# A change to a kernel

A Trainium2 kernel in raw Bass. Each change is traced through the code before it is run; then its result is given, and at the end why.

## The inputs

From the reference program:

~~~python
kernel_name = 'mk_seq_preln_d1_jaxref_r8_125019'
_drawn_inputs = setup_inputs
def setup_inputs(seed: int=0):
    np.random.seed(seed)
    _w = jnp.asarray
    def _L0_attn_setup():
        import jax, jax.numpy as jnp
        import numpy as np
        B, S, HID = (1, 256, 512)
        NH, NKV = (32, 8)
        HD = HID // NH
        GROUPS = NH // NKV
        ROPE_THETA = 10000.0
        def _rope_cos_sin(seq_len, head_dim, dtype=jnp.float32):
            inv_freq = 1.0 / ROPE_THETA ** (jnp.arange(0, head_dim, 2, dtype=jnp.float32) / head_dim)
            t = jnp.arange(seq_len, dtype=jnp.float32)
            freqs = jnp.outer(t, inv_freq)
            emb = jnp.concatenate([freqs, freqs], axis=-1)
            return (jnp.cos(emb).astype(dtype), jnp.sin(emb).astype(dtype))
        def _rotate_half(x):
            x1, x2 = jnp.split(x, 2, axis=-1)
            return jnp.concatenate([-x2, x1], axis=-1)
        def _apply_rope(x, cos, sin):
            return x * cos[None, None] + _rotate_half(x) * sin[None, None]
        key = jax.random.key(seed)
        k1, k2, k3, k4, k5 = jax.random.split(key, 5)
        return {'hidden_states': jax.random.normal(k1, (B, S, HID), jnp.float32), 'Wq': jax.random.normal(k2, (NH * HD, HID), jnp.float32) * 0.02, 'Wk': jax.random.normal(k3, (NKV * HD, HID), jnp.float32) * 0.02, 'Wv': jax.random.normal(k4, (NKV * HD, HID), jnp.float32) * 0.02, 'Wo': jax.random.normal(k5, (HID, NH * HD), jnp.float32) * 0.02}
    _L0_attn_in = _L0_attn_setup()
    def _L0_ffn_setup():
        import jax, jax.numpy as jnp
        import numpy as np
        HIDDEN = 512
        INTER = 1376
        key = jax.random.key(seed)
        k0, k1, k2, k3 = jax.random.split(key, 4)
        scale_h = 1.0 / np.sqrt(HIDDEN)
        scale_i = 1.0 / np.sqrt(INTER)
        return {'x': jax.random.normal(k0, (4, 32, HIDDEN), dtype=jnp.float32), 'w_gate': jax.random.normal(k1, (INTER, HIDDEN), dtype=jnp.float32) * scale_h, 'w_up': jax.random.normal(k2, (INTER, HIDDEN), dtype=jnp.float32) * scale_h, 'w_down': jax.random.normal(k3, (HIDDEN, INTER), dtype=jnp.float32) * scale_i}
    _L0_ffn_in = _L0_ffn_setup()
    _d = {'L0_attn_hidden_states': _L0_attn_in['hidden_states'], 'L0_attn_Wq': _L0_attn_in['Wq'], 'L0_attn_Wk': _L0_attn_in['Wk'], 'L0_attn_Wv': _L0_attn_in['Wv'], 'L0_attn_Wo': _L0_attn_in['Wo'], 'L0_ffn_w_gate': _L0_ffn_in['w_gate'], 'L0_ffn_w_up': _L0_ffn_in['w_up'], 'L0_ffn_w_down': _L0_ffn_in['w_down']}
    _x0 = _d['L0_attn_hidden_states']
    _d['L0_attn_hidden_states'] = jax.random.normal(jax.random.fold_in(jax.random.key(seed), 1), (2, 1024, 512), dtype=_x0.dtype)
    del _x0
    return _d
def setup_inputs(seed=0):
    import zlib
    import numpy as np
    out = dict(_drawn_inputs(seed))
    spreads = {}
    factors = {'L0_attn_Wq': 8.0, 'L0_attn_Wk': 8.0, 'L0_attn_Wv': 2.691, 'L0_attn_Wo': 2.788}
    for name, (base, spread) in spreads.items():
        noise = np.random.default_rng([zlib.crc32(name.encode()), seed]).standard_normal(out[name].shape)
        drawn = base * np.exp(spread * noise) if base else spread * noise
        out[name] = jnp.asarray(drawn.astype(out[name].dtype))
    for name, factor in factors.items():
        out[name] = (out[name] * factor).astype(out[name].dtype)
    return out
~~~

## The kernel

This version passes the check below. Parts that the changes do not touch are left out, as marked.

~~~python
from contextlib import ExitStack
import concourse.bass as bass
from concourse import mybir
ALU = mybir.AluOpType
ACT = mybir.ActivationFunctionType
F32 = mybir.dt.float32
F32R = mybir.dt.float32r
BF16 = mybir.dt.bfloat16
P = 128
HID = 512
KT = HID // P
BATCH, SEQ = 2, 1024
TOK = BATCH * SEQ
TT = TOK // P
ST = SEQ // P
NH, NKV = 32, 8
HD = HID // NH
GH = NH // NKV
QROWS, KROWS = NH * HD, NKV * HD
QK = QROWS + KROWS
QKV = QK + KROWS
QKT = QK // P
NG = BATCH * NKV
PARTS = 3
# ... lines 25 to 28 left out
CT = 4
CW = CT * P
EPS = 1e-5
SCALE = HD ** -0.5
NEG = -3.0e38
def wait(engine, sem, value):
    if not (isinstance(value, int) and value <= 0):
        engine.wait_ge(sem, value)
def wait_apart(engine, sem, value, passed):
    if not (isinstance(value, int) and value <= 0):
        engine.wait_ge(sem, value)
        if not isinstance(value, int):
            engine.sem_inc(passed, 1)
# ... lines 42 to 54 left out
def exists(t):
    return not isinstance(t, int) or 0 <= t < TT
def earlier(t, s):
    return t // 2 if isinstance(t, int) else (t - s) // 2
class Between:
    def __init__(self, nc, ctx):
        self.nc, self.ctx = nc, ctx
    def sb(self, name, shape, dt):
        return self.ctx.enter_context(self.nc.sbuf_tensor(name, shape, dt))
    def sem(self, name):
        return self.ctx.enter_context(self.nc.semaphore(name))
class ForB(Between):
    SLOTS = 3
    LOADS = PARTS * (PARTS + 1) + 1
    def __init__(self, nc, ctx):
        super().__init__(nc, ctx)
        self.v_all = self.sb("v_all", [P, NG, ST, 2 * HD], F32)
        self.parts = self.sb("parts", [P, PARTS, QKT, TOK], BF16)
        self.q_stack = [self.sb(f"q_stack{s}", [P, GH, SEQ], BF16) for s in range(self.SLOTS)]
        self.k_stack = [self.sb(f"k_stack{s}", [P, SEQ], BF16) for s in range(self.SLOTS)]
        self.mask = self.sb("mask", [P, SEQ], BF16)
        self.future = self.sb("future", [P, P], BF16)
        self.ident = self.sb("ident", [P, P], BF16)
        self.v_here = [self.sb(f"v_here{s}", [P, ST, 2 * HD], F32) for s in range(self.SLOTS)]
        self.parts_out = [self.sem(f"parts_out{b}") for b in range(BATCH)]
        self.stack_in = [self.sem(f"stack_in{s}") for s in range(self.SLOTS)]
    def constants(self, pool, ones_set, mask_set, ident_set):
# ... lines 82 to 86 left out
        pool.affine_select(out=self.mask[:, SEQ - P:], in_=self.mask[:, SEQ - P:], compare_op=ALU.is_ge, fill=NEG,
# ... lines 88 to 93 left out
    def load(self, sp, n, slot, q_parts, k_parts):
        done = self.stack_in[slot]
        rows = 0
        for m in range(PARTS):
            for r in range(PARTS - m):
                sp.dma_start(self.q_stack[slot][rows:rows + HD, :, :],
                             q_parts[m, bass.ds(n * GH * HD, GH * HD), :].rearrange("(h d) t -> d h t", d=HD)
                             ).then_inc(done, 16)
                sp.dma_start(self.k_stack[slot][rows:rows + HD, :], k_parts[r, bass.ds(n * HD, HD), :]).then_inc(done, 16)
                rows += HD
# ... lines 104 to 132 stand in the diff
        self.up_hi = self.sb("up_hi", [P, 2 * KT, INTER], F32R)
        self.up_lo = self.sb("up_lo", [P, 2 * KT, INTER], F32R)
# ... lines 135 to 141 stand in the diff
            return ctx.enter_context(nc.sbuf_tensor(name, shape, dt))
        def ps(name, shape):
# ... lines 144 to 150 stand in the diff
        sin = sb("a_sin", [P, TT, HD], F32)
        ident = sb("a_ident", [P, P], F32)
        x_in = sb("a_x_in", [P, 2, HID], F32)
# ... lines 154 to 158 left out
        xn = sb("a_xn", [P, 2, HID], F32)
        xn_hi = sb("a_xn_hi", [P, 2, HID], F32R)
        xn_lo = sb("a_xn_lo", [P, 2, HID], F32R)
# ... lines 162 to 165 left out
        xt_ps = ps("a_xt_ps", [P, 2, HID])
# ... lines 167 to 200 left out
        def store(engine, b):
            for done in (part0_done, part1_done, part2_done):
                engine.wait_ge(done, ST * (b + 1))
            for m in range(PARTS):
                at = bass.ds(b * SEQ, SEQ)
                engine.dma_start(q_parts[m, b * QROWS:(b + 1) * QROWS, :].rearrange("(c p) t -> p c t", p=P),
                                 parts[:, m, 0:QROWS // P, at]).then_inc(parts_out[b], 16)
                engine.dma_start(k_parts[m, b * KROWS:(b + 1) * KROWS, :],
                                 parts[:, m, QROWS // P, at]).then_inc(parts_out[b], 16)
        @block.sync
        def _(sp):
            sp.dma_start(x_in[:, 0, :], x[0:P, :]).then_inc(x_loaded[0], 16)
            sp.dma_start(x_in[:, 1, :], x[P:2 * P, :]).then_inc(x_loaded[1], 16)
            for k in range(KT):
                wait(sp, w_lo_ready, k - 1)
                sp.dma_start(w_raw[:, k % 2, :], wqkv_t[k * P:(k + 1) * P, :]).then_inc(weights_in[k % 2], 16)
            for b in range(BATCH):
                sp.dma_start(cos[:, b * ST:(b + 1) * ST, :], cos_t.rearrange("(t p) d -> p t d", p=P)).then_inc(tables_in, 16)
                sp.dma_start(sin[:, b * ST:(b + 1) * ST, :], sin_t.rearrange("(t p) d -> p t d", p=P)).then_inc(tables_in, 16)
            def load(t, s):
                sp.wait_ge(xn_done, t - 1)
                sp.dma_start(x_in[:, s, :], x[tok(t), :]).then_inc(x_loaded[s], 16)
# ... lines 223 to 231 left out
            sp.wait_ge(v_done, ST)
# ... lines 233 to 258 left out
        def _(act):
# ... lines 260 to 263 left out
            def hi(t, s):
                act.wait_ge(xt_done, t + 1)
                wait(act, qkv_done, t - 1)
                act.activation(xn_hi[:, s, :], xt_ps[:, s, :], ACT.Copy).then_inc(xn_hi_done, 1)
            def values(t, s):
                act.wait_ge(sin_done, 2 * t + 2)
                src = qkv_ps[:, s, QK:QKV].rearrange("p (g d) -> p g d", d=HD)
                act.activation(v_all[:, bass.ds(group_row(t), NKV), tile_of(t), 0:HD], src, ACT.Copy).then_inc(v_done, 1)
# ... lines 272 to 275 left out
            def first_parts(t, s):
                act.wait_ge(rt_done, t + 1)
                act.activation(parts[:, 0, :, tok(t)], rt_ps[:, 0:QK].rearrange("p (c t) -> p c t", c=QKT),
                               ACT.Copy).then_inc(part0_done, 1)
            def second_part(t, s):
                act.wait_ge(rest_done, t + 1)
                act.activation(parts[:, 1, :, tok(t)], rest[:, s, :].rearrange("p (c t) -> p c t", c=QKT),
                               ACT.Copy).then_inc(part1_done, 1)
            def step(t, s):
# ... lines 285 to 290 left out
                if isinstance(t, int) and t == -2:
                    for k in range(KT):
                        act.wait_ge(weights_in[k % 2], 16 * (k // 2 + 1))
                        act.activation(w_hi[:, k, :], w_raw[:, k % 2, :], ACT.Copy).then_inc(w_hi_ready, 1)
# ... lines 295 to 302 left out
        def _(dve):
# ... lines 304 to 314 left out
            def normalise(t, s):
                dve.wait_ge(std_done, t + 1)
                dve.reciprocal(rstd[:, s, :], std[:, s, :]).then_inc(rstd_done, 1)
                dve.wait_ge(rstd_done, t + 1)
                wait(dve, xt_done, t - 1)
                dve.tensor_scalar(xn[:, s, :], x_in[:, s, :], mean_var[:, s, 0:1], rstd[:, s, :],
                                  ALU.subtract, ALU.mult).then_inc(xn_done, 1)
# ... lines 322 to 325 left out
            def rotate(t, s):
# ... lines 327 to 330 left out
                dve.tensor_tensor(by_cos[:, s, :].rearrange("p (h d) -> p h d", d=HD), heads,
                                  cos[:, bass.ds(t, 1), :].to_broadcast([P, n, HD]),
                                  ALU.mult).then_inc(cos_done, 1)
                to = by_sin[:, s, :].rearrange("p (h d) -> p h d", d=HD)
                half = HD // 2
                for a, b in ((0, half), (half, 0)):
                    dve.tensor_tensor(to[:, :, a:a + half], heads[:, :, b:b + half],
                                      sin[:, bass.ds(t, 1), a:a + half].to_broadcast([P, n, half]),
                                      ALU.mult).then_inc(sin_done, 1)
# ... lines 340 to 367 left out
        def _(pe):
# ... lines 369 to 394 left out
            def step(t, s):
                if exists(t + 1):
                    x_transposes(t + 1, 1 - s)
                if exists(t - 2):
                    r_transposes(t - 2, s)
                if exists(t):
                    if isinstance(t, int) and t == 0:
                        pe.wait_ge(w_lo_ready, KT)
# ... lines 403 to 405 left out
def phase_b(nc, q_parts, k_parts, for_b, wo_t, for_c, o_vals, o_sums, recips):
    UNITS = GH * ST
    AHEAD = 6
    TURN = 2
    SLOTS, LOADS = for_b.SLOTS, for_b.LOADS
    HALF = SEQ // 2
    CHUNKS = [(hf, j) for hf in range(2) for j in range((hf + 1) * ST // 2)]
    NC = len(CHUNKS)
# ... lines 414 to 420 stand in the diff
            self.n, self.slot, self.turn = SLOTS * p + k, k % SLOTS, p + k // SLOTS
        def next(self, by=1):
            return At(self.p, self.k + by)
        def has(self, by=1):
            return not isinstance(self.n, int) or self.n + by < NG
    def start_of(c):
        hf, j = CHUNKS[c]
        q0 = max(hf * HALF, j * P)
        return q0, (hf + 1) * HALF - q0
    def unit_of(u):
        return ST - 1 - u // GH, u % GH
    def banks_of(u):
        wide = unit_of(u)[0] >= ST // 2
# ... lines 434 to 440 left out
    def plan():
        events = [("u", 1, u) for u in range(AHEAD, UNITS)]
        events += [("u", 2, u) for u in range(TURN)] + [("t", 1, 0)] + [("u", 2, u) for u in range(TURN, AHEAD)]
        cost = [P * (unit_of(u)[0] + 1) + 90 if kind == "u" else P for kind, _, u in events]
        work = [start_of(c)[1] + 100 for c in range(NC) for _ in range(GH)]
        out, e, done, made = [], 0, 0, 0
        for wk in work:
            made += wk
            here = []
            while e < len(events) and (done + cost[e] / 2) * sum(work) <= made * sum(cost):
                here.append(events[e])
                done += cost[e]
                e += 1
            out.append(here)
        out[-1] += events[e:]
# ... lines 456 to 461 stand in the diff
            for k in range(1, SLOTS + 1):
                step(At(p, k))
        for n in range(NG - 3, NG):
            step(At(n // SLOTS, n % SLOTS))
    with ExitStack() as ctx:
        def sb(name, shape, dt):
            return ctx.enter_context(nc.sbuf_tensor(name, shape, dt))
        def ps(name, shape, dt=F32):
            return ctx.enter_context(nc.psum_tensor(name, shape, dt))
        def sem(name):
            return ctx.enter_context(nc.semaphore(name))
# ... lines 473 to 480 stand in the diff
        maxima = sb("b_maxima", [P, SLOTS, UNITS], F32)
# ... lines 482 to 488 stand in the diff
        turn_ps = max_ps[0:PARTS * UNITS, 0:P // 2].bitcast(BF16)
        scores_max = sem("b_scores_max")
        max_read = sem("b_max_read")
        neg_done = sem("b_neg_done")
        turned = sem("b_turned")
        turn_copied = sem("b_turn_copied")
        neg_in = sem("b_neg_in")
        scores_exp = sem("b_scores_exp")
# ... lines 497 to 511 stand in the diff
        def _(sp):
            def neg_rows(g):
                sp.wait_ge(turn_copied, g.n + 1)
# ... lines 515 to 554 stand in the diff
                mx, rs, ng = maxima[:, g.slot, :], max_rest, neg_max
                base = SPLIT * g.n
                pool.wait_ge(max_read, UNITS * (g.n + 1))
                wait_apart(pool, turned, g.n, pool_passed)
                pool.tensor_scalar(ng[:, 0, :], mx, -1.0, None, ALU.mult).then_inc(neg_done, 1)
# ... lines 560 to 562 left out
                pool.tensor_scalar(ng[:, 1, :], rs[:, 0, :], -1.0, None, ALU.mult).then_inc(neg_done, 1)
                wait_apart(pool, neg_done, base + 3, pool_passed)
                pool.tensor_tensor(rs[:, 1, :], rs[:, 0, :], ng[:, 1, :], ALU.add).then_inc(neg_done, 1)
                wait_apart(pool, neg_done, base + 4, pool_passed)
                pool.tensor_scalar(ng[:, 2, :], rs[:, 1, :], -1.0, None, ALU.mult).then_inc(neg_done, 1)
            split(At(0, 0))
# ... lines 569 to 574 stand in the diff
        @block.scalar
        def _(act):
            def copy_turn(g):
                act.wait_ge(turned, g.n + 1)
                wait(act, neg_in, 16 * PARTS * g.n)
# ... lines 580 to 587 stand in the diff
                    for h in range(GH):
                        i = c * GH + h
                        act.wait_ge(scores_exp, GH * NC * g.n + i + 1)
                        if h == 0:
                            wait(act, pv_done, NC * g.n + c - PRING + 1)
                        if i == TURN_AT and g.has(1):
                            copy_turn(g.next(1))
                        act.activation(probs[:, c % PRING, h, 0:w], exp_ps[:, i % ERING, 0:w], ACT.Exp,
                                       scale=SCALE).then_inc(exp_done, 1)
                    if c == 1 and not (isinstance(g.n, int) and g.n == 0):
                        copy_o(g.next(-1), 1)
                    if c == ST // 2 + 1:
                        copy_o(g, 0)
            copy_turn(At(0, 0))
            over_groups(act, step)
            copy_o(At(0, NG - 1), 1)
        @block.vector
        def _(dve):
            def unit(g, u):
                i, h = unit_of(u)
                w = P * (i + 1)
                b0 = HALF * banks_of(u)[0]
                dve.wait_ge(scores_max, UNITS * g.n + u + 1)
                wait_apart(dve, max_read, UNITS * g.n + u - 3, dve_passed)
                dve.tensor_tensor_reduce(masked[:, u % 4, 0:w], max_ps[:, b0:b0 + w], mask[:, SEQ - w:], 1.0, NEG,
                                         ALU.add, ALU.max, maxima[:, g.slot, h * ST + i:h * ST + i + 1]).then_inc(max_read, 1)
            for u in range(UNITS):
                unit(At(0, 0), u)
# ... lines 616 to 625 stand in the diff
            over_groups(dve, step)
        @block.tensor
        def _(pe):
            def stacked(g):
                pe.wait_ge(stack_in[g.slot], 16 * LOADS * (g.turn + 1))
            def max_scores(g, u):
# ... lines 632 to 638 left out
                b0 = HALF * banks_of(u)[0]
                for k0 in range(0, w, HALF):
                    n = min(HALF, w - k0)
                    mm = pe.matmul(max_ps[:, b0 + k0:b0 + k0 + n], q_stack[g.slot][0:STACK, h, i * P:(i + 1) * P],
# ... lines 643 to 649 left out
            def exp_scores(g, c, h):
                hf, j = CHUNKS[c]
# ... lines 652 to 655 left out
                wait(pe, exp_done, GH * NC * g.n + i - ERING + 1)
# ... lines 657 to 661 left out
            def times_values(g, c):
                hf, j = CHUNKS[c]
                q0, w = start_of(c)
                pe.wait_ge(exp_done, GH * (NC * g.n + c + 1))
                if j == 0:
                    wait(pe, o_copied, 2 * g.n + hf)
# ... lines 668 to 696 left out
def split_weights(pool, pieces, loaded, hi_ready, lo_ready):
    def load(k):
        wait(pool, lo_ready, k - 1)
        pool.dma_start(pieces[k][1], pieces[k][0]).then_inc(loaded[k % 2], 16)
    load(0)
    for k, (_, raw, hi, lo) in enumerate(pieces):
        if k + 1 < len(pieces):
            load(k + 1)
        pool.wait_ge(loaded[k % 2], 16 * (k // 2 + 1))
# ... lines 706 to 708 left out
def phase_c(nc, x, o_vals, o_sums, recips, x1, xn_t, wgu_t, for_c, for_d):
    XRING = 4
    with ExitStack() as ctx:
        def sb(name, shape, dt):
            return ctx.enter_context(nc.sbuf_tensor(name, shape, dt))
        def ps(name, shape):
# ... lines 715 to 729 stand in the diff
        stats = sb("c_stats", [P, 2, 6], F32)
        mean_var = sb("c_mean_var", [P, 2, 2], F32)
        std = sb("c_std", [P, 2, 1], F32)
        rstd = sb("c_rstd", [P, 2, 1], F32)
        xn = sb("c_xn", [P, 2, HID], F32)
        xt_sb = sb("c_xt_sb", [P, 2, HID], F32)
        y_ps = ps("c_y_ps", [P, 2, HID])
        xt_ps = ps("c_xt_ps", [P, 2, HID])
        x_loaded = [sem(f"c_x_loaded{s}") for s in range(2)]
# ... lines 739 to 751 stand in the diff
        x1_done = sem("c_x1_done")
        stats_done = sem("c_stats_done")
        var_done = sem("c_var_done")
# ... lines 755 to 763 left out
        sp_passed = sem("c_sp_passed")
        block = ctx.enter_context(nc.Block())
        def tok(t):
            return bass.ds(t * P, P)
        def twice(s, t):
            return 16 * (t // 2 + 1) if isinstance(t, int) else 8 * (t - s) + 16
        def is_last(t, by=0):
# ... lines 771 to 783 stand in the diff
            def load_piece(t):
                q = piece(t)
                wait_apart(sp, up_lo_ready, t - 2, sp_passed)
                wait_apart(sp, up_loaded, 8 * t, sp_passed)
                sp.dma_start(flat(up_raw, q % 2), wgu_t[bass.ds(q * P, P), :]).then_inc(up_loaded, 16)
            def step(t, s):
                if exists(t + 2):
                    if not isinstance(t, int) or t >= 0:
                        load_o(t + 2, s)
# ... lines 793 to 804 stand in the diff
                    sp.dma_start(for_d.xn_raw[:, :, :], xn_t[:, 0:CW].rearrange("(k p) t -> p k t", p=P)).then_inc(xn_loaded, 16)
            over_tiles(sp, step)
            for s in range(2):
                sp.wait_ge(x1_stored[s], 8 * TT)
                sp.wait_ge(xt_stored[s], 8 * TT)
        @block.gpsimd
# ... lines 811 to 829 stand in the diff
        @block.scalar
# ... lines 831 to 839 stand in the diff
                act.activation(flat(up_hi, q), flat(up_raw, q % 2), ACT.Copy).then_inc(up_hi_ready, 2)
            def std_of(t, s):
                act.wait_ge(var_done, t + 1)
                wait(act, rstd_done, t - 1)
                act.activation(std[:, s, :], mean_var[:, s, 1:2], ACT.Sqrt, bias=eps[:, :]).then_inc(std_done, 1)
            def out(t, s):
                act.wait_ge(xt_done, t + 1)
                if isinstance(t, int):
# ... lines 848 to 850 left out
                act.activation(xt_sb[:, s, :], xt_ps[:, s, :], ACT.Copy).then_inc(xt_copied, 1)
# ... lines 852 to 854 left out
            def store_xt(t, s):
                act.wait_ge(xt_copied, t + 1)
                act.dma_start(xn_t[:, tok(t)].rearrange("(k p) t -> p k t", p=P),
                              xt_sb[:, s, :].rearrange("p (k t) -> p k t", k=KT)).then_inc(xt_stored[s], 16)
            def step(t, s):
                if exists(t + 1):
                    hi(t + 1, 1 - s)
                if exists(t - 2):
                    out(t - 2, s)
                if exists(t - 1):
                    std_of(t - 1, 1 - s)
                    store_x1(t - 1, 1 - s)
                if exists(t - 2):
                    store_xt(t - 2, s)
                if s == 0 and exists(t):
                    piece_hi(t)
                if is_last(t, 1):
                    act.wait_ge(xn_loaded, 16)
                    for k in range(KT):
                        act.activation(for_d.xn_hi[:, 0, k, :], for_d.xn_raw[:, k, :], ACT.Copy).then_inc(xn_hi_done, 1)
            over_tiles(act, step)
        @block.vector
        def _(dve):
# ... lines 878 to 884 stand in the diff
                dve.wait_ge(x_loaded[s], twice(s, t))
                if isinstance(t, int):
                    wait(dve, x1_stored[s], 16 * (t // 2))
# ... lines 888 to 898 left out
            def normalise(t, s):
                dve.wait_ge(std_done, t + 1)
                dve.reciprocal(rstd[:, s, :], std[:, s, :]).then_inc(rstd_done, 1)
                dve.wait_ge(rstd_done, t + 1)
                wait(dve, xt_done, t - 1)
                dve.tensor_scalar(xn[:, s, :], x1_sb[:, s, :], mean_var[:, s, 0:1], rstd[:, s, :],
                                  ALU.subtract, ALU.mult).then_inc(xn_done, 1)
            def step(t, s):
                if exists(t - 1):
                    residual(t - 1, 1 - s)
                    first_moments(t - 1, 1 - s)
                    moments(t - 1, 1 - s)
                if exists(t + 1):
                    lo(t + 1, 1 - s)
# ... lines 913 to 920 stand in the diff
                dve.tensor_tensor(for_d.xn_lo[:, 0, k, :], for_d.xn_raw[:, k, :], for_d.xn_hi[:, 0, k, :].bitcast(F32),
                                  ALU.subtract).then_inc(xn_lo_done, 1)
        @block.tensor
        def _(pe):
            def products(t, s):
                pe.wait_ge(attn_lo_done, t + 1)
                wait(pe, x1_done, t - 1)
                n = 0
                for k in range(KT):
                    for a, w in ((attn_hi, w_hi), (attn_hi, w_lo), (attn_lo, w_hi)):
                        mm = pe.matmul(y_ps[:, s, :], a[:, s, k, :], w[:, k, :], start=(n == 0), stop=(n == 3 * KT - 1))
# ... lines 932 to 939 left out
            def step(t, s):
                if exists(t - 2):
                    x_transposes(t - 2, s)
                if exists(t):
# ... lines 944 to 946 left out
def phase_d(nc, wd_t, x1, xn_t, out, for_d, from_c):
    NCH = TT // CT
    SPLIT_AT = 4
    def rows(i):
        return min(P, INTER - i * P)
    with ExitStack() as ctx:
        def sb(name, shape, dt):
            return ctx.enter_context(nc.sbuf_tensor(name, shape, dt))
        def ps(name, shape):
            return ctx.enter_context(nc.psum_tensor(name, shape, F32))
        def sem(name):
            return ctx.enter_context(nc.semaphore(name))
# ... lines 959 to 970 stand in the diff
        wd_loaded = [sem(f"d_wd_loaded{s}") for s in range(2)]
        wd_hi_ready = sem("d_wd_hi_ready")
        wd_lo_ready = sem("d_wd_lo_ready")
# ... lines 974 to 992 left out
        def is_first(c):
            return isinstance(c, int) and c == 0
        def has_next(c):
            return not isinstance(c, int) or c + 1 < NCH
        def slot(tensor, c, k):
# ... lines 998 to 1003 left out
        def _(sp):
            def load_xn(c):
                wait(sp, xn_lo_done, KT * (c - 1))
                sp.dma_start(xn_raw[:, :, :], xn_t[:, bass.ds(c * CW, CW)].rearrange("(k p) t -> p k t", p=P)).then_inc(xn_in, 16)
            def load_x1(c):
                wait(sp, out_stored, 16 * CT * c)
                sp.dma_start(y_sb[:, :, :], x1[bass.ds(c * CW, CW), :].rearrange("(a p) n -> p a n", p=P)).then_inc(x1_loaded, 16)
            def store(c):
                for a in range(CT):
                    sp.wait_ge(out_done, CT * c + a + 1)
                    sp.dma_start(out[bass.ds(c * CW + a * P, P), :], y_sb[:, a, :]).then_inc(out_stored, 16)
# ... lines 1015 to 1029 left out
        def _(act):
            def split_xn(c, k):
                act.wait_ge(xn_in, 16 * c)
                wait(act, u_done, IT * (c - 1))
                act.activation(slot(xn_hi, c, k), xn_raw[:, k, :], ACT.Copy).then_inc(xn_hi_done, 1)
            def silu(c, i):
# ... lines 1036 to 1039 left out
                act.activation(gate[0:r, i % 2, :], g_ps[0:r, i % 2, :], ACT.Silu).then_inc(gate_done, 1)
            def hi(c, i):
# ... lines 1042 to 1045 left out
                act.activation(h_hi[0:r, i % 2, :], prod[0:r, :], ACT.Copy).then_inc(h_hi_done, 1)
# ... lines 1047 to 1058 left out
        def _(dve):
            def split_xn(c, k):
                dve.wait_ge(xn_hi_done, KT * (c - 1) + k + 1)
# ... lines 1062 to 1064 left out
            def product(c, i):
# ... lines 1066 to 1070 left out
                dve.tensor_tensor(prod[0:r, :], u_ps[0:r, i % 2, :], gate[0:r, i % 2, :], ALU.mult).then_inc(prod_done, 1)
# ... lines 1072 to 1094 left out
        def _(pe):
            def up(c, i, w, bank, done):
                r = rows(i)
                n = 0
                for k in range(KT):
                    cols = slice(i * P, i * P + r)
                    if i == 0:
                        wait(pe, xn_lo_done, 0 if is_first(c) else KT * (c - 1) + k + 1)
# ... lines 1103 to 1105 left out
                mm.then_inc(done, 1)
# ... lines 1107 to 1119 left out
            def chunk(c):
                for i in range(IT):
# ... lines 1122 to 1126 left out
                    elif not is_first(c):
                        down(c - 1, IT - 1)
            over_chunks(pe, chunk)
            down(NCH - 1, IT - 1)
def transformer_layer(nc, x, wqkv_t, wo_t, wgu_t, wd_t, cos_t, sin_t, out):
    q_parts = nc.dram_tensor("q_parts", [PARTS, BATCH * QROWS, SEQ], BF16, kind="Internal").ap()
# ... lines 1133 to 1146 stand in the diff
        phase_d(nc, wd_t, x1, xn_t, out, for_d, for_c)
def kernel(L0_attn_hidden_states, L0_attn_Wq, L0_attn_Wk, L0_attn_Wv, L0_attn_Wo, L0_ffn_w_gate, L0_ffn_w_up,
           L0_ffn_w_down):
# ... lines 1150 to 1152 left out
    inv_freq = (1.0 / np.float32(10000.0) ** (np.arange(0, HD, 2, dtype=np.float32) / np.float32(HD))).astype(np.float32)
    angle = np.outer(np.arange(SEQ, dtype=np.float32), inv_freq).astype(np.float32)
    cos_t = np.concatenate([np.cos(angle), np.cos(angle)], axis=1).astype(np.float32)
    sin_t = np.concatenate([-np.sin(angle), np.sin(angle)], axis=1).astype(np.float32)
    def turned(w):
        return np.ascontiguousarray(np.asarray(w).T)
    arrays = {
        "x": np.ascontiguousarray(np.asarray(L0_attn_hidden_states).reshape(TOK, HID)),
        "wqkv_t": turned(np.concatenate([np.asarray(L0_attn_Wq), np.asarray(L0_attn_Wk), np.asarray(L0_attn_Wv)], axis=0)),
# ... lines 1162 to 1174 left out
~~~

## The check

Each version is built for the chip and then run in the instruction-level simulator with its race detector on. The run must end, and the outputs must be finite and agree with the reference within bounds. A version can fail by a data race, a semaphore race, a deadlock, NaN or inf, wrong values, a read of memory that it has not written, or a refusal by the build. The simulator fills memory that was never written with NaN and refuses most reads of bytes that still belong to an earlier tile. The race detector takes semaphore waits and drains, with what follows from them, as order. Queue order serves between TensorE's matmuls and transposes, except in the row-tile case below; on another engine it does not order a compute instruction's write after an earlier compute instruction's read, whatever the distance. It also counts as data races, when nothing orders them, two engines on one PSUM bank and 32-partition quadrant, reads included; two matmuls from different row tiles of one tiling mode into one bank and quadrant; and two Pool instructions in which different Q7 cores both read or both write the same 16 partitions, the cores being counted from each operand's start partition. A wait on an engine's compute instruction covers its earlier compute instructions. Most reads of SBUF or PSUM bytes last written under another tensor's name are refused, padding included.

## Change 1, to the kernel above

~~~diff
--- before.py
+++ after.py
@@ -104,29 +104,60 @@
         sp.dma_start(self.v_here[slot][:, :, :], self.v_all[:, bass.ds(n, 1), :, :].rearrange("p a j d -> p (a j) d")
                      ).then_inc(done, 16)
 class ForC(Between):
-    CHUNKS = 4
-    CHUNK = SEQ // CHUNKS
+    RING = 4
     def __init__(self, nc, ctx):
         super().__init__(nc, ctx)
         self.w_hi = self.sb("wo_hi", [P, KT, HID], F32R)
         self.w_lo = self.sb("wo_lo", [P, KT, HID], F32R)
-        self.o_in = self.sb("o_in", [P, 2, KT, P], F32)
-        self.r_in = self.sb("r_in", [P, 2, KT, P], F32)
+        self.o_in = self.sb("o_in", [P, self.RING, KT, P], F32)
+        self.o_last = self.sb("o_last", [P, SEQ], F32)
         self.o_loaded = [self.sem(f"o_loaded{s}") for s in range(2)]
-    def load(self, sp, o_vals, recips, t, s):
-        for dst, src in ((self.o_in, o_vals), (self.r_in, recips)):
-            rows = src.rearrange("g r t -> (g r) t")[bass.ds(t // ST * HID, HID), bass.ds(t % ST * P, P)]
-            sp.dma_start(dst[:, s, :, :], rows.rearrange("(k p) t -> p k t", p=P)).then_inc(self.o_loaded[s], 16)
-    def load_sums(self, sp, o_sums, b, sums, loaded):
-        o_sums = o_sums.rearrange("g h t -> (g h) t")
-        for c in range(self.CHUNKS):
-            sp.dma_start(sums[c * NH:(c + 1) * NH, :], o_sums[b * NH:(b + 1) * NH, c * self.CHUNK:(c + 1) * self.CHUNK]
-                         ).then_inc(loaded, 16)
-    def store_recips(self, sp, recips, b, inverted, stored):
-        rows = recips[b * NKV:(b + 1) * NKV, :, :].rearrange("g (h d) t -> (g h) d t", d=HD)
-        for c in range(self.CHUNKS):
-            sp.dma_start(rows[:, :, c * self.CHUNK:(c + 1) * self.CHUNK],
-                         inverted[c * NH:(c + 1) * NH, :].unsqueeze(1).to_broadcast([NH, HD, self.CHUNK])).then_inc(stored, 16)
+    def load(self, sp, o_vals, t, s):
+        rows = o_vals.rearrange("g r t -> (g r) t")[bass.ds(t // ST * HID, HID), bass.ds(t % ST * P, P)]
+        sp.dma_start(self.o_in[:, bass.ds(t % self.RING, 1), :, :].rearrange("p a k t -> p (a k) t"),
+                     rows.rearrange("(k p) t -> p k t", p=P)).then_inc(self.o_loaded[s], 16)
+class Sums:
+    COLS = GH * SEQ // P
+    def __init__(self, nc, ctx, phase, o_vals, o_sums, recips):
+        self.o_vals, self.o_sums, self.recips = o_vals, o_sums, recips
+        self.spread = ctx.enter_context(nc.sbuf_tensor(f"{phase}_sums", [P, self.COLS], F32))
+        self.inverted = ctx.enter_context(nc.sbuf_tensor(f"{phase}_inverted", [P, self.COLS], F32))
+        self.factors = ctx.enter_context(nc.sbuf_tensor(f"{phase}_factors", [P, SEQ], F32))
+        self.sums_out = ctx.enter_context(nc.semaphore(f"{phase}_sums_out"))
+        self.sums_in = ctx.enter_context(nc.semaphore(f"{phase}_sums_in"))
+        self.inverted_done = ctx.enter_context(nc.semaphore(f"{phase}_inverted_done"))
+        self.inverted_out = ctx.enter_context(nc.semaphore(f"{phase}_inverted_out"))
+        self.factors_in = ctx.enter_context(nc.semaphore(f"{phase}_factors_in"))
+        self.scaled = ctx.enter_context(nc.semaphore(f"{phase}_scaled"))
+        self.stored = ctx.enter_context(nc.semaphore(f"{phase}_o_stored"))
+    def group(self, dram, n):
+        return dram[bass.ds(n, 1), :, :]
+    def send(self, sp, o, n, done):
+        sp.dma_start(self.group(self.o_sums, n).rearrange("a h t -> (a h) t"), o[HD:P:2 * HD, :]).then_inc(self.sums_out, 16)
+        sp.wait_ge(self.sums_out, 16 * (done + 1))
+        sp.dma_start(self.spread[:, :], self.group(self.o_sums, n).rearrange("a h (c j) -> (a h c) j", j=self.COLS)
+                     ).then_inc(self.sums_in, 16)
+    def invert(self, dve, done):
+        dve.wait_ge(self.sums_in, 16 * (done + 1))
+        wait(dve, self.inverted_out, 16 * done)
+        dve.reciprocal(self.inverted[:, :], self.spread[:, :]).then_inc(self.inverted_done, 1)
+    def send_inverted(self, sp, n, done):
+        sp.wait_ge(self.inverted_done, done + 1)
+        sp.dma_start(self.group(self.recips, n).rearrange("a h (c j) -> (a h c) j", j=self.COLS), self.inverted[:, :]
+                     ).then_inc(self.inverted_out, 16)
+    def fetch_factors(self, sp, n, done):
+        sp.wait_ge(self.inverted_out, 16 * (done + 1))
+        for h in range(GH):
+            row = self.recips[bass.ds(n, 1), h:h + 1, :].rearrange("a h t -> (a h) t")
+            sp.dma_start(self.factors[h * 2 * HD:(h + 1) * 2 * HD, :], row.to_broadcast([2 * HD, SEQ])).then_inc(self.factors_in, 16)
+    def scale(self, pool, o, done):
+        pool.wait_ge(self.factors_in, 16 * GH * (done + 1))
+        pool.tensor_tensor(o, o, self.factors[:, :], ALU.mult).then_inc(self.scaled, 1)
+    def store(self, sp, o, n, done):
+        sp.wait_ge(self.scaled, done + 1)
+        for h in range(GH):
+            sp.dma_start(self.o_vals[bass.ds(n, 1), h * HD:(h + 1) * HD, :].rearrange("a p t -> (a p) t"),
+                         o[h * 2 * HD:(h * 2 + 1) * HD, :]).then_inc(self.stored, 16)
 class ForD(Between):
     def __init__(self, nc, ctx):
         super().__init__(nc, ctx)
@@ -135,7 +166,7 @@
         self.xn_raw = self.sb("ffn_xn_raw", [P, KT, CW], F32)
         self.xn_hi = self.sb("ffn_xn_hi", [P, 2, KT, CW], F32R)
         self.xn_lo = self.sb("ffn_xn_lo", [P, 2, KT, CW], F32R)
-def phase_a(nc, x, wqkv_t, cos_t, sin_t, q_parts, k_parts, for_b):
+def phase_a(nc, x, wqkv_t, cos_t, sin_t, q_parts, k_parts, for_b, for_c):
     v_all, parts, parts_out = for_b.v_all, for_b.parts, for_b.parts_out
     with ExitStack() as ctx:
         def sb(name, shape, dt):
@@ -144,7 +175,7 @@
             return ctx.enter_context(nc.psum_tensor(name, shape, F32))
         def sem(name):
             return ctx.enter_context(nc.semaphore(name))
-        w_raw = sb("a_w_raw", [P, 2, QKV], F32)
+        w_raw = for_c.o_in[:, :, :, :].rearrange("p (s a) k t -> p s (a k t)", s=2)[:, :, 0:QKV]
         w_hi = sb("a_w_hi", [P, KT, QKV], F32R)
         w_lo = sb("a_w_lo", [P, KT, QKV], F32R)
         cos = sb("a_cos", [P, TT, HD], F32)
@@ -414,7 +445,6 @@
     DIAG = [c for c, (hf, j) in enumerate(CHUNKS) if j * P >= hf * HALF]
     PRING = 4
     ERING = 3
-    STORES = GH + 1
     class At:
         def __init__(self, p, k):
             self.p, self.k = p, k
@@ -456,6 +486,10 @@
         return out
     PLAN = plan()
     TURN_AT = next(i for i, here in enumerate(PLAN) if ("t", 1, 0) in here)
+    def is_first(g):
+        return isinstance(g.n, int) and g.n == 0
+    def is_last(g):
+        return isinstance(g.n, int) and g.n == NG - 1
     def over_groups(engine, step):
         step(At(0, 0))
         with engine.Fori(0, (NG - 4) // SLOTS) as p:
@@ -473,8 +507,7 @@
         q_stack, k_stack, v_here = for_b.q_stack, for_b.k_stack, for_b.v_here
         mask, future, ident = for_b.mask, for_b.future, for_b.ident
         stack_in = for_b.stack_in
-        sums = sb("b_sums", [P, for_c.CHUNK], F32)
-        inverted = sb("b_inverted", [P, for_c.CHUNK], F32)
+        sums = Sums(nc, ctx, "b", o_vals, o_sums, recips)
         wo_raw = sb("b_wo_raw", [P, 2, HID], F32)
         probs = sb("b_probs", [P, PRING, GH, HALF], F32)
         masked = sb("b_masked", [P, 4, SEQ], BF16)
@@ -482,7 +515,7 @@
         max_rest = sb("b_max_rest", [P, 2, UNITS], F32)
         neg_max = sb("b_neg_max", [P, PARTS, UNITS], BF16)
         neg_max_t = sb("b_neg_max_t", [PARTS * UNITS, P], BF16)
-        o_sb = sb("b_o_sb", [P, 2, HALF], F32)
+        o_sb = [sb(f"b_o_sb{s}", [P, SEQ], F32) for s in range(SLOTS)]
         max_ps = ps("b_max_ps", [P, 2 * SEQ])
         exp_ps = ps("b_exp_ps", [P, ERING, HALF])
         o_ps = ps("b_o_ps", [P, HALF])
@@ -497,15 +530,12 @@
         exp_done = sem("b_exp_done")
         pv_done = sem("b_pv_done")
         o_copied = sem("b_o_copied")
-        sums_in = sem("b_sums_in")
-        inverted_done = sem("b_inverted_done")
-        recips_out = sem("b_recips_out")
         wo_loaded = [sem(f"b_wo_loaded{s}") for s in range(2)]
         wo_hi_ready = sem("b_wo_hi_ready")
         wo_lo_ready = sem("b_wo_lo_ready")
         dve_passed = sem("b_dve_passed")
         pool_passed = sem("b_pool_passed")
-        o_stored = [sem(f"b_o_stored{s}") for s in range(2)]
+        o_stored = sums.stored
         block = ctx.enter_context(nc.Block())
         SPLIT = 5
         @block.sync
@@ -515,40 +545,29 @@
                 for m in range(PARTS):
                     sp.dma_start(q_stack[g.slot][STACK + m:STACK + m + 1, :, :].rearrange("m h (i t) -> m (h i) t", t=P),
                                  neg_max_t[m * UNITS:(m + 1) * UNITS, :]).then_inc(neg_in, 16)
-            def store(g, hf):
-                sp.wait_ge(o_copied, 2 * g.n + hf + 1)
-                cols = slice(hf * HALF, (hf + 1) * HALF)
-                for h in range(GH):
-                    sp.dma_start(o_vals[bass.ds(g.n, 1), h * HD:(h + 1) * HD, cols].rearrange("a p t -> (a p) t"),
-                                 o_sb[h * 2 * HD:(h * 2 + 1) * HD, hf, :]
-                                 ).then_inc(o_stored[hf], 16)
-                sp.dma_start(o_sums[bass.ds(g.n, 1), :, cols].rearrange("a h t -> (a h) t"), o_sb[HD:P:2 * HD, hf, :]).then_inc(o_stored[hf], 16)
             def step(g):
-                if isinstance(g.n, int) and g.n == NG - 3:
-                    sp.wait_ge(o_stored[0], 16 * STORES * g.n)
-                    sp.wait_ge(o_stored[1], 16 * STORES * (g.n - 1))
-                    for_c.load_sums(sp, o_sums, 0, sums, sums_in)
-                if isinstance(g.n, int) and g.n == NG - 1:
-                    sp.wait_ge(inverted_done, 1)
-                    for_c.store_recips(sp, recips, 0, inverted, recips_out)
+                last = g.next(-1)
                 if g.has(2):
                     wait(sp, pv_done, NC * g.n)
                     g2 = g.next(2)
                     for_b.load(sp, g2.n, g2.slot, q_parts, k_parts)
-                if not (isinstance(g.n, int) and g.n == 0):
-                    store(g.next(-1), 1)
-                store(g, 0)
+                if not is_first(g):
+                    sp.wait_ge(o_copied, 2 * g.n)
+                    sums.send(sp, o_sb[last.slot], last.n, last.n)
+                    sums.send_inverted(sp, last.n, last.n)
+                    sums.fetch_factors(sp, last.n, last.n)
                 if g.has(1):
                     neg_rows(g.next(1))
+                if not is_first(g):
+                    sp.wait_ge(o_stored, 16 * GH * g.n)
+                    sums.store(sp, o_sb[last.slot], last.n, last.n)
+            sp.sem_inc(o_stored, 16 * GH)
             neg_rows(At(0, 0))
             sp.wait_ge(for_b.parts_out[1], 16 * 2 * PARTS)
             over_groups(sp, step)
-            sp.wait_ge(recips_out, 16 * for_c.CHUNKS)
+            sp.wait_ge(o_stored, 16 * GH * NG)
             for t in range(2):
-                for_c.load(sp, o_vals, recips, t, t)
-            store(At(0, NG - 1), 1)
-            sp.wait_ge(o_stored[0], 16 * STORES * NG)
-            sp.wait_ge(o_stored[1], 16 * STORES * NG)
+                for_c.load(sp, o_vals, t, t)
         @block.gpsimd
         def _(pool):
             def split(g):
@@ -569,6 +588,9 @@
             split_weights(pool, [(wo_t[k * P:(k + 1) * P, :], wo_raw[:, k % 2, :], for_c.w_hi[:, k, :], for_c.w_lo[:, k, :])
                                  for k in range(KT)], wo_loaded, wo_hi_ready, wo_lo_ready)
             def step(g):
+                if not is_first(g):
+                    last = g.next(-1)
+                    sums.scale(pool, o_sb[last.slot][:, :], last.n)
                 if g.has(1):
                     split(g.next(1))
             over_groups(pool, step)
@@ -580,8 +602,9 @@
                 act.activation(neg_max_t[:, :], turn_ps, ACT.Copy).then_inc(turn_copied, 1)
             def copy_o(g, hf):
                 act.wait_ge(pv_done, NC * g.n + (NC if hf else ST // 2))
-                wait(act, o_stored[hf], 16 * STORES * g.n)
-                act.activation(o_sb[:, hf, :], o_ps[:, :], ACT.Copy).then_inc(o_copied, 1)
+                wait(act, o_stored, 16 * GH * g.n)
+                o = for_c.o_last if is_last(g) else o_sb[g.slot]
+                act.activation(o[:, hf * HALF:(hf + 1) * HALF], o_ps[:, :], ACT.Copy).then_inc(o_copied, 1)
             def step(g):
                 for c in range(NC):
                     q0, w = start_of(c)
@@ -616,10 +639,9 @@
             for u in range(AHEAD):
                 unit(At(0, 1), u)
             def step(g):
-                if isinstance(g.n, int) and g.n == NG - 2:
-                    dve.wait_ge(sums_in, 16 * for_c.CHUNKS)
-                    dve.reciprocal(inverted[:, :], sums[:, :]).then_inc(inverted_done, 1)
-                for here in PLAN:
+                for i, here in enumerate(PLAN):
+                    if i == len(PLAN) // 3 and not is_first(g):
+                        sums.invert(dve, g.next(-1).n)
                     for kind, by, u in here:
                         if kind == "u" and g.has(by):
                             unit(g.next(by), u)
@@ -715,15 +737,13 @@
             return ctx.enter_context(nc.psum_tensor(name, shape, F32))
         def sem(name):
             return ctx.enter_context(nc.semaphore(name))
-        w_hi, w_lo, o_in, r_in, o_loaded = for_c.w_hi, for_c.w_lo, for_c.o_in, for_c.r_in, for_c.o_loaded
+        w_hi, w_lo, o_in, o_loaded, o_last = for_c.w_hi, for_c.w_lo, for_c.o_in, for_c.o_loaded, for_c.o_last
         up_hi, up_lo = for_d.up_hi, for_d.up_lo
         ident = sb("c_ident", [P, P], F32)
         eps = sb("c_eps", [P, 1], F32)
-        sums = sb("c_sums", [P, for_c.CHUNK], F32)
-        inverted = sb("c_inverted", [P, for_c.CHUNK], F32)
+        sums = Sums(nc, ctx, "c", o_vals, o_sums, recips)
         up_raw = sb("c_up_raw", [P, 2, INTER], F32)
         x_in = sb("c_x_in", [P, XRING, HID], F32)
-        attn = sb("c_attn", [P, 2, KT, P], F32)
         attn_hi = sb("c_attn_hi", [P, 2, KT, P], F32R)
         attn_lo = sb("c_attn_lo", [P, 2, KT, P], F32R)
         x1_sb = sb("c_x1_sb", [P, 2, HID], F32)
@@ -739,13 +759,9 @@
         x1_stored = [sem(f"c_x1_stored{s}") for s in range(2)]
         xt_stored = [sem(f"c_xt_stored{s}") for s in range(2)]
         pool_const = sem("c_pool_const")
-        sums_in = sem("c_sums_in")
-        inverted_done = sem("c_inverted_done")
-        recips_out = sem("c_recips_out")
         up_loaded = sem("c_up_loaded")
         up_hi_ready = sem("c_up_hi_ready")
         up_lo_ready = sem("c_up_lo_ready")
-        attn_done = sem("c_attn_done")
         attn_hi_done = sem("c_attn_hi_done")
         attn_lo_done = sem("c_attn_lo_done")
         y_done = sem("c_y_done")
@@ -771,13 +787,16 @@
             return isinstance(t, int) and t == TT - 1 + by
         def piece(t):
             return t // 2
+        def attn(t):
+            return o_in[:, bass.ds(t % for_c.RING, 1), :, :].rearrange("p a k t -> p (a k) t")
         def flat(tensor, i):
             return tensor[:, bass.ds(i, 1), :].rearrange("p a n -> p (a n)")
         @block.sync
         def _(sp):
             def load_o(t, s):
-                wait(sp, attn_done, t - 1)
-                for_c.load(sp, o_vals, recips, t, s)
+                wait_apart(sp, attn_lo_done, t - for_c.RING + 1, sp_passed)
+                wait_apart(sp, attn_hi_done, t - 1, sp_passed)
+                for_c.load(sp, o_vals, t, s)
             def load_x(t, s):
                 wait(sp, x1_done, t - XRING + 1)
                 sp.dma_start(flat(x_in, t % XRING), x[tok(t), :]).then_inc(x_loaded[s], 16)
@@ -793,12 +812,15 @@
                     load_x(t + 2, s)
                     if s == 0:
                         load_piece(t + 2)
-                if isinstance(t, int) and t == -2:
-                    for_c.load_sums(sp, o_sums, 1, sums, sums_in)
+                if isinstance(t, int) and t == -1:
+                    sums.send(sp, o_last, NG - 1, 0)
+                if isinstance(t, int) and t == 1:
+                    sums.send_inverted(sp, NG - 1, 0)
+                if isinstance(t, int) and t == 2:
+                    sums.fetch_factors(sp, NG - 1, 0)
                 if isinstance(t, int) and t == 3:
-                    sp.wait_ge(inverted_done, 1)
-                    for_c.store_recips(sp, recips, 1, inverted, recips_out)
-                    sp.wait_ge(recips_out, 16 * for_c.CHUNKS)
+                    sums.store(sp, o_last, NG - 1, 0)
+                    sp.wait_ge(sums.stored, 16 * GH)
                 if is_last(t):
                     for r in range(2):
                         sp.wait_ge(xt_stored[r], 8 * CT)
@@ -811,19 +833,14 @@
         def _(pool):
             identity(pool, pool_const, ident, 0)
             pool.memset(eps[:, :], EPS).then_inc(pool_const, 1)
-            def normalise_sums(t, s):
-                pool.wait_ge(o_loaded[s], 2 * twice(s, t))
-                wait(pool, attn_hi_done, t - 1)
-                wait(pool, attn_lo_done, t - 1)
-                pool.tensor_tensor(attn[:, s, :, :], o_in[:, s, :, :], r_in[:, s, :, :], ALU.mult).then_inc(attn_done, 1)
             def piece_lo(t):
                 q = piece(t)
                 pool.wait_ge(up_hi_ready, t + 2)
                 pool.tensor_tensor(flat(up_lo, q), flat(up_raw, q % 2), flat(up_hi, q).bitcast(F32),
                                    ALU.subtract).then_inc(up_lo_ready, 2)
             def step(t, s):
-                if exists(t + 2):
-                    normalise_sums(t + 2, s)
+                if isinstance(t, int) and t == 2:
+                    sums.scale(pool, o_last[:, :], 0)
                 if s == 1 and exists(t - 1):
                     piece_lo(t - 1)
             over_tiles(pool, step)
@@ -831,9 +848,9 @@
         def _(act):
             act.wait_ge(pool_const, 3)
             def hi(t, s):
-                act.wait_ge(attn_done, t + 1)
+                act.wait_ge(o_loaded[s], twice(s, t))
                 wait(act, y_done, t - 1)
-                act.activation(attn_hi[:, s, :, :], attn[:, s, :, :], ACT.Copy).then_inc(attn_hi_done, 1)
+                act.activation(attn_hi[:, s, :, :], attn(t), ACT.Copy).then_inc(attn_hi_done, 1)
             def piece_hi(t):
                 q = piece(t)
                 act.wait_ge(up_loaded, 8 * t + 16)
@@ -878,7 +895,7 @@
             def lo(t, s):
                 dve.wait_ge(attn_hi_done, t + 1)
                 wait(dve, y_done, t - 1)
-                dve.tensor_tensor(attn_lo[:, s, :, :], attn[:, s, :, :], attn_hi[:, s, :, :].bitcast(F32),
+                dve.tensor_tensor(attn_lo[:, s, :, :], attn(t), attn_hi[:, s, :, :].bitcast(F32),
                                   ALU.subtract).then_inc(attn_lo_done, 1)
             def residual(t, s):
                 dve.wait_ge(y_done, t + 1)
@@ -913,8 +930,7 @@
                 if exists(t - 1):
                     normalise(t - 1, 1 - s)
                 if isinstance(t, int) and t == 0:
-                    dve.wait_ge(sums_in, 16 * for_c.CHUNKS)
-                    dve.reciprocal(inverted[:, :], sums[:, :]).then_inc(inverted_done, 1)
+                    sums.invert(dve, 0)
             over_tiles(dve, step)
             for k in range(KT):
                 dve.wait_ge(xn_hi_done, k + 1)
@@ -959,12 +975,12 @@
         up_hi, up_lo = for_d.up_hi, for_d.up_lo
         xn_raw, xn_hi, xn_lo = for_d.xn_raw, for_d.xn_hi, for_d.xn_lo
         h_hi, h_lo = from_c.w_hi, from_c.w_lo
-        gate = from_c.o_in[:, :, :, :].rearrange("p s a t -> p s (a t)")
-        wd_raw = from_c.r_in[:, :, :, :].rearrange("p s a t -> p s (a t)")
+        gate = from_c.o_in[:, 0:2, :, :].rearrange("p s k t -> p s (k t)")
+        wd_raw = from_c.o_in[:, 2:4, :, :].rearrange("p s k t -> p s (k t)")
+        prod = from_c.o_last[:, 0:CW]
         wd_hi = sb("d_wd_hi", [P, IT, HID], F32R)
         wd_lo = sb("d_wd_lo", [P, IT, HID], F32R)
         y_sb = sb("d_y_sb", [P, CT, HID], F32)
-        prod = sb("d_prod", [P, CW], F32)
         g_ps = ps("d_g_ps", [P, 2, CW])
         u_ps = ps("d_u_ps", [P, 2, CW])
         y_ps = ps("d_y_ps", [P, CT, HID])
@@ -1133,14 +1149,14 @@
     k_parts = nc.dram_tensor("k_parts", [PARTS, BATCH * KROWS, SEQ], BF16, kind="Internal").ap()
     o_vals = nc.dram_tensor("o_vals", [NG, GH * HD, SEQ], F32, kind="Internal").ap()
     o_sums = nc.dram_tensor("o_sums", [NG, GH, SEQ], F32, kind="Internal").ap()
-    recips = nc.dram_tensor("recips", [NG, GH * HD, SEQ], F32, kind="Internal").ap()
+    recips = nc.dram_tensor("recips", [NG, GH, SEQ], F32, kind="Internal").ap()
     x1 = nc.dram_tensor("x1", [TOK, HID], F32, kind="Internal").ap()
     xn_t = nc.dram_tensor("xn_t", [HID, TOK], F32, kind="Internal").ap()
     with ExitStack() as until_d:
         for_c = ForC(nc, until_d)
         with ExitStack() as until_b:
             for_b = ForB(nc, until_b)
-            phase_a(nc, x, wqkv_t, cos_t, sin_t, q_parts, k_parts, for_b)
+            phase_a(nc, x, wqkv_t, cos_t, sin_t, q_parts, k_parts, for_b, for_c)
             phase_b(nc, q_parts, k_parts, for_b, wo_t, for_c, o_vals, o_sums, recips)
         for_d = ForD(nc, until_d)
         phase_c(nc, x, o_vals, o_sums, recips, x1, xn_t, wgu_t, for_c, for_d)
~~~

### Trace

1. Hunks in order.
- ForC: `r_in` goes, `o_in` becomes a ring of 4 tiles, `o_last` [P, SEQ] is new, and `load` is one DMA.
- `Sums`: spread, inverted and factors tiles, seven semaphores, seven helpers.
- Phase a: `w_raw` becomes a view of `o_in`.
- Phase b: `o_sb` becomes three whole-group tiles. SP sends sums, fetches factors and stores. Pool scales, DVE inverts, ACT copies. `o_stored` is primed by `sem_inc`.
- Phase c: `attn` is now `o_in` itself. Group 15 is finished at t = -1 to 3.
- Phase d: `gate`, `wd_raw` and `prod` are views of ForC tensors.
- `recips` shrinks to [NG, GH, SEQ].

2. Shapes. HD = 512/32 = 16, GH = 4, NG = 16, QROWS = 512, KROWS = 128, QKV = 768, ST = 8, NC = 12. `w_raw`: [P,4,4,128] regrouped with s=2 gives [P,2,1024], and 0:768 fits. COLS = 4·1024/128 = 32, and "(a h c) j" gives 128 rows of 32. The h stride 1024 equals 32·32, so the merge is regular in DRAM. Factor rows h·32 to h·32+31 cover all 128 partitions. Sum rows `o[HD:P:2 * HD, :]` are 16, 48, 80, 112, the same form as the removed store. The broadcast reads one DRAM row into 32 partitions; the Trainium skill allows a DMA source to repeat. Shapes hold.

3. One group's chain in phase b, at SP step g = 1 (group 0). SP waits `o_copied` ≥ 2, so both halves are copied. It writes o_sums, waits `sums_out` ≥ 16, and reads spread (`sums_in` 16). DVE waits `sums_in` ≥ 16 and inverts. SP waits `inverted_done` ≥ 1 and writes recips. `inverted_out` ≥ 16 precedes the four factor DMAs (`factors_in` 64). Pool waits 16·4·1 = 64, multiplies in place and increments `scaled`. SP waits `scaled` ≥ 1 and stores four blocks. Could Pool overwrite `o` while the sums DMA still reads it? No: `sp.wait_ge(self.sums_out, 16 * (done + 1))` comes earlier in that chain.

4. Reuse of single buffers. Spread is rewritten in step g+1, after SP's `inverted_done` wait in step g. Inverted is rewritten after `wait(dve, self.inverted_out, 16 * done)`. Factors are rewritten only after SP has passed the `scaled` wait in `store`, the end of the previous step. All three counts advance by exactly one group's worth, and the next DMA issues after the earlier full count was waited for, so no partial counts mix.

5. `o_stored` with the prime of 64. At step g SP waits 64·g: the prime plus groups 0..g-2. For g = 1 only the prime counts; for g = 2 it is the prime plus group 0's four DMAs; for g = 15 it is the prime plus groups 0..13. Only then are group g-1's stores issued. ACT's `wait(act, o_stored, 16 * GH * g.n)` in `copy_o` for group g therefore means group g-2 is stored, later than the needed g-3 of the same slot. The final wait 64·16 is the prime plus groups 0..14. Could DMAs of a later group meet an earlier wait in place of an earlier group's? No, each batch follows SP's own wait. The DMA page's rule that a semaphore be 0 at first DMA use is not kept, since 64 is already there. It has no visible numerical effect here, as every threshold includes the 64. This stays a residual doubt, not a finding.

6. Is there a deadlock in phase b? DVE stops at PLAN index 48/3 = 16 in step g for group g-1's sums. Those need ACT's `copy_o(g.next(-1), 1)` at c == 1, that is after exp index 7, plus `pv_done` 12·g. PE order is partly left out. ACT needs scores only to index 7, and DVE has served the units of plan entries 0..15 by then. SP's own step g needs `pv_done` 12·g, the same point. Pool runs scale(g-1) before split(g+1); split feeds the "t" event, which stands late in the plan. SP's `neg_rows` precedes `store`, and needs the turn copied within step g, after split. ACT's copy_o(g,0) needs group g-2's store, from SP step g-1. No cycle appears.

7. Edge groups. Step 15 is At(5,0); `next(-1)` gives k = -1, n = 14, slot -1 % 3 = 2 = 14 % 3. DVE's invert sits outside the `g.has(by)` test, so it runs at step 15 too. Group 15 goes to `o_last` in both halves: `is_last` sees int 15 in the step and in `At(0, NG - 1)`. In the loop n runs 1..12, so a register value never is 15.

8. Phase c, ring. Tile t's load waits `attn_lo_done` ≥ t-3 and `attn_hi_done` ≥ t-1. Tile 4 (slot 0) waits lo(0) and hi(0..2), so both readers of slot 0 are done. `o_loaded[s]` rises 16 per load, and `twice` gives 16 for t = 0 and 32 for t = 2. Tile 2's load follows hi(0), so the count is unambiguous. lo(t) follows hi(t), which follows the load. In the loop, `8 * (t - s) + 16` agrees.

9. Phase c, group 15. SP sends at -1; DVE inverts at step 0; SP writes recips at 1, fetches at 2 and stores at 3. `over_tiles` is left out; the passing code tested int t at -2, 0 and 3, which does not itself print the values between. Pool's step 2 waits for SP's step 2, whose `load_piece(4)` needs `up_lo_ready` ≥ 2 from Pool's step 1: earlier, so no cycle. SP step 3 needs Pool's scale. SP step 2's load_o(4) needs hi(2) at ACT step 1, which needs y_done 1 from PE step 0. Do batch 1 tiles read group 15 early? Tile 8 is loaded at t = 6, after `sp.wait_ge(sums.stored, 16 * GH)`; tiles up to 5 at t ≤ 3 lie in batch 0.

10. Phase b's tail: tiles 0 and 1 are loaded after groups 0..14 are stored, and they need groups 0..7. `o_in` bytes in phases a and d are written and read under the same name, and so are `o_last` bytes as `prod`.

11. Space, in bytes per partition. Phase d: ForC 8192·2 + 8192 + 4096 = 28672; ForD 44032·2 + 8192 + 16384·2 = 129024; wd_hi/lo 22528·2 = 45056; y_sb 8192. The sum is 210944 against the about 208 KiB the Trainium skill gives as usable, so about 1,900 remain. The phase's tensor list is wholly printed. Phase b: ForB 114176 + 28672 + about 62784 = 205632. Both fit. Phase a shrinks, losing 6144 for 4096.

12. Operands. Pool's `tensor_tensor` is SBUF only, with partitions starting at 0 throughout, so the cores match. ACT reads o_ps into SBUF. Reciprocals are taken of positive sums, and the sum rows are scaled harmlessly.

13. Weighing: nothing fails on the printed lines. The riskiest new access is Pool's in-place scale of `o_sb`, closed by `pool.wait_ge(self.factors_in, 16 * GH * (done + 1))` behind SP's `sums_out` wait. Remaining doubt lies in the primed DMA semaphore, the tight phase d space and the unseen loop helper. The forecast is a pass.

Verdict before the run: it passes the check (chance of passing: 79 in 100).

### Result

The version passed the check.

## Why change 1 passed

A near version failed with a semaphore race:

~~~text
SemaphoreRace: SP (I-6592) increments semaphore 100:o_loaded0 from 16 to 32 and is not ordered after Activation (I-6786)'s wait for it >= 16, which can be met by SP (I-1531) (incremented it to 16) and also by this update: on hardware the wait may pass after either.
~~~

From that version to this one:

~~~diff
--- before.py
+++ after.py
@@ -795,5 +795,6 @@
         def _(sp):
             def load_o(t, s):
-                wait(sp, attn_lo_done, t - for_c.RING + 1)
+                wait_apart(sp, attn_lo_done, t - for_c.RING + 1, sp_passed)
+                wait_apart(sp, attn_hi_done, t - 1, sp_passed)
                 for_c.load(sp, o_vals, t, s)
             def load_x(t, s):
~~~

The easiest place to break was the ring's load in phase c. `o_in` now has four slots, so reuse of a slot only asks for `attn_lo_done` at t - 3, while `o_loaded` still has two semaphores. For tile 2 that wait is on -1, so `wait` emits nothing.

The near version had only that wait. Its load of tile 2 (likely I-6592) raises `o_loaded0` from 16 to 32. Nothing orders it after Activation's `act.wait_ge(o_loaded[s], twice(s, t))` for tile 0, which waits for 16. The first increment, likely tile 0's load at the end of phase b, is I-1531. The rule comes from the message: the wait may be met by either update. The DMA page supports the hazard: two DMAs in flight on one semaphore can fill the count before the first has landed.

This version adds `wait_apart(sp, attn_hi_done, t - 1, sp_passed)`. For tile 2 it waits for 1, so hi(0), and with it the wait at 16, is over before the load issues. The same holds for each t against t - 2 on that semaphore. Before the change, `wait(sp, attn_done, t - 1)` gave this order through Pool's wait. Slot reuse is closed separately: tile 4 waits for lo(0).

The trace in hindsight. Step 8 decided it: "Tile 2's load follows hi(0), so the count is unambiguous" is exactly what the near version lacked. Step 13 ranked Pool's in-place scale as riskiest instead, and its closing line there also holds.

Step 9 rested on the left-out `over_tiles`, step 6 on left-out PE lines. Step 11's "wholly printed" is a guess, since part of phase d is left out, and step 12's positive sums rest on left-out lines. The pass settles for the checker the doubts on space, the loop helper and the cycle, and that it accepts the primed `o_stored`. On a chip the primed count, against the DMA page's rule of 0 at first use, stays open (not run).

To carry over. When a buffer ring is deepened but its DMA-completion semaphores are not, check whether each load is still ordered after the consumer's wait on the earlier load of the same semaphore, or after that earlier load's own increments, apart from the wait that frees the slot; the near version's load of tile 2 was not.
